# Raw-Bass gated cross-attention plus FP4 MLP kernel: setup ordering between the Vector and Scalar engines around the folded router in acc_ps

A Trainium2 kernel in raw Bass, reviewed for correctness before it was run.

## The reference

~~~python
import numpy as np
import jax
import jax.numpy as jnp
def _softmax(x, axis=-1):
    return jax.nn.softmax(x, axis=axis)
def _gelu(x):
    return jax.nn.gelu(x, approximate=True)
def _silu(x):
    return jax.nn.silu(x)
def _sigmoid(x):
    return jax.nn.sigmoid(x)
def _layernorm(x, axis=-1, eps=1e-05):
    m = jnp.mean(x, axis=axis, keepdims=True)
    v = jnp.var(x, axis=axis, keepdims=True)
    return (x - m) / jnp.sqrt(v + eps)
def _scatter_add(tgt, idx, src, axis=0):
    return tgt.at[idx].add(src)
def _segment_sum(src, seg, n):
    return jax.ops.segment_sum(src, seg, n)
kernel_name = 'mk_flamingo_gated_d1_seqx_r8_09de60'
def setup_inputs(seed: int=0):
    np.random.seed(seed)
    _w = jnp.asarray
    def _rec_inputs():
        import jax
        import jax.numpy as jnp
        _rk = jax.random.key(seed)
        x = -0.000125 + 0.9999 * jax.random.normal(jax.random.fold_in(_rk, 1), (8, 256, 256), jnp.float32)
        _lenS = 256 - jax.random.randint(jax.random.fold_in(_rk, 7), (8,), 0, max(1, 256 // 4) + 1, jnp.int32)
        _lenS2 = 64 - jax.random.randint(jax.random.fold_in(_rk, 8), (8,), 0, max(1, 64 // 4) + 1, jnp.int32)
        _ctx_2048P = jax.random.normal(jax.random.fold_in(_rk, 11), (8, 16, 256), jnp.float32)
        _ctx_2048c = jax.random.dirichlet(jax.random.fold_in(_rk, 511), 0.3 * jnp.ones((16,), jnp.float32), (8, 64))
        _ctx_2048t = jnp.einsum('bsk,bkd->bsd', _ctx_2048c, _ctx_2048P)
        _ctx_2048t = _ctx_2048t * jax.lax.rsqrt(jnp.mean(jnp.square(_ctx_2048t)) + 1e-12) * 0.953939
        ctx_2048 = 0.00222621 + 0.99962 * (_ctx_2048t + 0.3 * jax.random.normal(jax.random.fold_in(_rk, 611), (8, 64, 256), jnp.float32))
        itok_Sx4_0_63 = jax.random.randint(jax.random.fold_in(_rk, 12), (256, 4), 0, 64, jnp.int32)
        _g = jax.random.normal(jax.random.fold_in(_rk, 9001), (2, 1), jnp.float32)
        _g = jnp.sign(_g) * jnp.maximum(jnp.abs(_g), 1.0) + (_g == 0) * 1.0
        g_xattn = _g[0]
        g_ffn = _g[1]
        return (x, ctx_2048, itok_Sx4_0_63, g_xattn, g_ffn)
    x, ctx_2048, itok_Sx4_0_63, g_xattn, g_ffn = _rec_inputs()
    def _L0_xattn_setup():
        import math
        import jax, jax.numpy as jnp
        import numpy as np
        B, S, D, N, K, TOPK = (4, 512, 256, 64, 4, 2)
        key = jax.random.key(seed)
        k0, k1, k2, k3, k4 = jax.random.split(key, 5)
        token_states = jax.random.normal(k0, (B, S, D), dtype=jnp.float32)
        set_states = jax.random.normal(k1, (B, N, D), dtype=jnp.float32)
        desc_router = jax.random.normal(k2, (N, D), dtype=jnp.float32)
        token_to_sets = jax.random.randint(k3, (S, K), 0, N)
        bound = 1.0 / math.sqrt(D)
        W_q = jax.random.uniform(k4, (D, D), jnp.float32, -bound, bound)
        b_q = jnp.zeros((D,), jnp.float32)
        return {'token_states': token_states, 'set_states': set_states, 'desc_router': desc_router, 'W_q': W_q, 'b_q': b_q, 'token_to_sets': token_to_sets}
    _L0_xattn_all = _L0_xattn_setup()
    _L0_xattn_in = {k: v for k, v in _L0_xattn_all.items() if k in ('desc_router', 'W_q', 'b_q')}
    del _L0_xattn_all
    def _L0_ffn_setup():
        import jax, jax.numpy as jnp
        import numpy as np
        BLOCK_SIZE = 32
        HIDDEN_SIZE = 256
        MLP_DIM = 2048
        NVFP4_LUT = jnp.array([0.0, 0.5, 1.0, 1.5, 2.0, 3.0, 4.0, 6.0, 0.0, -0.5, -1.0, -1.5, -2.0, -3.0, -4.0, -6.0], dtype=jnp.float32)
        def dequant_nvfp4(W_packed, scales, block=BLOCK_SIZE):
            N = W_packed.shape[0]
            low = W_packed & 15
            high = W_packed >> 4 & 15
            idx = jnp.stack([low, high], axis=-1).reshape(N, -1)
            vals = NVFP4_LUT[idx]
            K = vals.shape[1]
            vals = vals.reshape(N, K // block, block) * scales[:, :, None]
            return vals.reshape(N, K)
        key = jax.random.key(seed)
        ks = jax.random.split(key, 7)
        x = jax.random.normal(ks[0], (4, 32, HIDDEN_SIZE), dtype=jnp.float32)
        gate_W_packed = jax.random.randint(ks[1], (MLP_DIM, HIDDEN_SIZE // 2), 0, 32, dtype=jnp.int32)
        gate_scales = jax.random.uniform(ks[2], (MLP_DIM, HIDDEN_SIZE // BLOCK_SIZE), dtype=jnp.float32) * 0.1 + 0.001
        up_W_packed = jax.random.randint(ks[3], (MLP_DIM, HIDDEN_SIZE // 2), 0, 32, dtype=jnp.int32)
        up_scales = jax.random.uniform(ks[4], (MLP_DIM, HIDDEN_SIZE // BLOCK_SIZE), dtype=jnp.float32) * 0.1 + 0.001
        down_W_packed = jax.random.randint(ks[5], (HIDDEN_SIZE, MLP_DIM // 2), 0, 32, dtype=jnp.int32)
        down_scales = jax.random.uniform(ks[6], (HIDDEN_SIZE, MLP_DIM // BLOCK_SIZE), dtype=jnp.float32) * 0.1 + 0.001
        return {'x': x, 'gate_W_packed': gate_W_packed, 'gate_scales': gate_scales, 'up_W_packed': up_W_packed, 'up_scales': up_scales, 'down_W_packed': down_W_packed, 'down_scales': down_scales}
    _L0_ffn_all = _L0_ffn_setup()
    _L0_ffn_in = {k: v for k, v in _L0_ffn_all.items() if k in ('gate_W_packed', 'gate_scales', 'up_W_packed', 'up_scales', 'down_W_packed', 'down_scales')}
    del _L0_ffn_all
    return {'x': x, 'ctx_2048': ctx_2048, 'itok_Sx4_0_63': itok_Sx4_0_63, 'g_xattn': g_xattn, 'g_ffn': g_ffn, 'L0_xattn_desc_router': _L0_xattn_in['desc_router'], 'L0_xattn_W_q': _L0_xattn_in['W_q'], 'L0_xattn_b_q': _L0_xattn_in['b_q'], 'L0_ffn_gate_W_packed': _L0_ffn_in['gate_W_packed'], 'L0_ffn_gate_scales': _L0_ffn_in['gate_scales'], 'L0_ffn_up_W_packed': _L0_ffn_in['up_W_packed'], 'L0_ffn_up_scales': _L0_ffn_in['up_scales'], 'L0_ffn_down_W_packed': _L0_ffn_in['down_W_packed'], 'L0_ffn_down_scales': _L0_ffn_in['down_scales']}
def reference(x, ctx_2048, itok_Sx4_0_63, g_xattn, g_ffn, L0_xattn_desc_router, L0_xattn_W_q, L0_xattn_b_q, L0_ffn_gate_W_packed, L0_ffn_gate_scales, L0_ffn_up_W_packed, L0_ffn_up_scales, L0_ffn_down_W_packed, L0_ffn_down_scales):
    import jax
    import jax.numpy as jnp
    def _L0_xattn_ref(token_states, set_states, desc_router, W_q, b_q, token_to_sets):
        import math
        import jax, jax.numpy as jnp
        import numpy as np
        B, S, D, N, K, TOPK = (4, 512, 256, 64, 4, 2)
        batch, seq_len, d = token_states.shape
        num_sets = set_states.shape[1]
        scale = 1.0 / math.sqrt(d)
        q = jnp.einsum('bsd,ed->bse', token_states, W_q) + b_q
        scores = jnp.einsum('bse,ne->bsn', q, desc_router) * scale
        valid = token_to_sets >= 0
        mask = ((token_to_sets[:, :, None] == jnp.arange(num_sets)[None, None, :]) & valid[:, :, None]).any(axis=1)
        neg_inf = jnp.array(-jnp.inf, scores.dtype)
        scores = jnp.where(mask[None, :, :], scores, neg_inf)
        topk_vals, topk_idx = jax.lax.top_k(scores, TOPK)
        b_i = jnp.arange(batch)[:, None, None]
        s_i = jnp.arange(seq_len)[None, :, None]
        scores = jnp.full_like(scores, neg_inf).at[b_i, s_i, topk_idx].set(topk_vals)
        weights = jax.nn.softmax(scores, axis=-1)
        return jnp.einsum('bsn,bnd->bsd', weights, set_states)
    def _L0_ffn_ref(x, gate_W_packed, gate_scales, up_W_packed, up_scales, down_W_packed, down_scales):
        import jax, jax.numpy as jnp
        import numpy as np
        BLOCK_SIZE = 32
        HIDDEN_SIZE = 256
        MLP_DIM = 2048
        NVFP4_LUT = jnp.array([0.0, 0.5, 1.0, 1.5, 2.0, 3.0, 4.0, 6.0, 0.0, -0.5, -1.0, -1.5, -2.0, -3.0, -4.0, -6.0], dtype=jnp.float32)
        def dequant_nvfp4(W_packed, scales, block=BLOCK_SIZE):
            N = W_packed.shape[0]
            low = W_packed & 15
            high = W_packed >> 4 & 15
            idx = jnp.stack([low, high], axis=-1).reshape(N, -1)
            vals = NVFP4_LUT[idx]
            K = vals.shape[1]
            vals = vals.reshape(N, K // block, block) * scales[:, :, None]
            return vals.reshape(N, K)
        B, S, H = x.shape
        xt = x.reshape(B * S, H)
        Wg = dequant_nvfp4(gate_W_packed, gate_scales)
        Wu = dequant_nvfp4(up_W_packed, up_scales)
        Wd = dequant_nvfp4(down_W_packed, down_scales)
        gate = jnp.einsum('th,nh->tn', xt, Wg)
        up = jnp.einsum('th,nh->tn', xt, Wu)
        gelu = jnp.tanh(0.7978845608028654 * (gate + 0.044715 * gate ** 3)) * gate * 0.5 + gate * 0.5
        inter = gelu * up
        out = jnp.einsum('tn,hn->th', inter, Wd)
        return out.reshape(B, S, H)
    x = x + jnp.tanh(g_xattn[0]) * _L0_xattn_ref(_layernorm(x, axis=-1), ctx_2048, L0_xattn_desc_router, L0_xattn_W_q, L0_xattn_b_q, itok_Sx4_0_63)
    x = x + jnp.tanh(g_ffn[0]) * _L0_ffn_ref(_layernorm(x, axis=-1), L0_ffn_gate_W_packed, L0_ffn_gate_scales, L0_ffn_up_W_packed, L0_ffn_up_scales, L0_ffn_down_W_packed, L0_ffn_down_scales)
    return x
_drawn_inputs = setup_inputs
def setup_inputs(seed=0):
    import zlib
    import numpy as np
    out = dict(_drawn_inputs(seed))
    spreads = {'L0_xattn_b_q': (0.0, 0.1)}
    factors = {}
    for name, (base, spread) in spreads.items():
        noise = np.random.default_rng([zlib.crc32(name.encode()), seed]).standard_normal(out[name].shape)
        drawn = base * np.exp(spread * noise) if base else spread * noise
        out[name] = jnp.asarray(drawn.astype(out[name].dtype))
    for name, factor in factors.items():
        out[name] = (out[name] * factor).astype(out[name].dtype)
    return out
~~~

## The kernel before

This version failed with a data race:

~~~text
PsumBankConflict: PSUM bank conflict (core 0): Activation READ(acc_ps) and the earlier DVE READ(acc_ps) both use PSUM bank 5, partitions 0-31, and nothing orders them: the earlier instruction is DVE instruction #29 and engine Activation is only synchronized with DVE instructions through #10. Two engines may not access one 2048-byte PSUM bank within the same 32-partition quadrant at the same time, reads included and whether or not their bytes overlap (here partitions 0-127 on DVE and 0-127 on Activation): the bank is one single-ported RAM per partition and the hardware does not arbitrate. On trn2 the NEFF runs to completion and NRT reports TRAINIUM_NC_ERROR_TYPE_PSUM_COLLISION (NRT_EXEC_COMPLETED_WITH_ERR, code 1004), a colliding read can return corrupted data and a colliding Activation or DVE write is mostly dropped; measured for every pairing of a PE write, an Activation read or write and a DVE read or write in one block, clean across quadrants and across banks. Order the two with a semaphore wait, or put them on different banks. (neuron-cc's scheduler fences such pairs, in a pass concourse does not run; Tile serializes the accesses to each PSUM bank.)
[cut]
~~~

~~~python
from contextlib import ExitStack
import concourse.bass as bass
from concourse import mybir
ALU = mybir.AluOpType
ACT = mybir.ActivationFunctionType
F32 = mybir.dt.float32
F32R = mybir.dt.float32r
F16 = mybir.dt.float16
I32 = mybir.dt.int32
U32 = mybir.dt.uint32
P = 128
LN_EPS = 1e-5
MASKED = -3.0e38
GELU_CUBIC = 0.044715
GELU_SCALE = 0.7978845608028654
FP4_SHIFT = 16384.0
def build_program(
    nc: bass.Bass,
    x: bass.AP,
    ctx_sets: bass.AP,
    token_sets: bass.AP,
    g_xattn: bass.AP,
    g_ffn: bass.AP,
    router: bass.AP,
    w_q: bass.AP,
    b_q: bass.AP,
    gate_packed: bass.AP,
    gate_scales: bass.AP,
    up_packed: bass.AP,
    up_scales: bass.AP,
    down_packed: bass.AP,
    down_scales: bass.AP,
    out: bass.AP,
):
    BATCH, SEQ, D = x.shape
    SETS = ctx_sets.shape[1]
    PICKS = token_sets.shape[1]
    MLP = gate_packed.shape[0]
    KT = D // P
    TILES = BATCH * SEQ // P
    CT = 4
    CHUNKS = TILES // CT
    TOK = CT * P
    HALVES = SEQ // P
    CB = CT // HALVES
    UNITS = MLP // P
    CODES = 3 * D // 2
    WU = 3 * D
    BLK = 32
    SU = WU // BLK
    PG = 2
    PRING = 4
    RING = 4
    SCORE_SCALE = float(D) ** -0.5
    assert KT == 2 and HALVES == 2 and UNITS % RING == 0 and down_packed.shape[0] == D
    AT_STATS, AT_NORM = 1, 3
    AT_OUT = 3
    AT_LN1, AT_SCORES, AT_WEIGHTS, AT_PT, AT_PV = 4, 6, 7, 9, 10
    AT_NORM2, AT_LN2 = 12, 13
    LEAD = 2
    DECODE_LEAD = 3
    x_v = x.rearrange("b (h p) d -> p (b h) d", p=P)
    out_v = out.rearrange("b (h p) d -> p (b h) d", p=P)
    ctx_v = ctx_sets.rearrange("b n d -> n b d")
    with ExitStack() as stack:
        def sb(name, shape, dt=F32):
            return stack.enter_context(nc.sbuf_tensor(name, shape, dt))
        def psum(name, shape):
            return stack.enter_context(nc.psum_tensor(name, shape, F32))
        def sem(name):
            return stack.enter_context(nc.semaphore(name))
        x_sb = sb("x_sb", [P, TILES, D])
        ctx_sb = sb("ctx_sb", [SETS, BATCH, D])
        tok_sb = sb("tok_sb", [P, HALVES, PICKS], I32)
        tok_f = sb("tok_f", [P, HALVES, PICKS])
        router_sb = sb("router_sb", [SETS, D])
        wq_sb = sb("wq_sb", [P, KT, D])
        bq_sb = sb("bq_sb", [P, KT])
        bq_wide = sb("bq_wide", [P, KT, P])
        router_t = sb("router_t", [P, KT, SETS])
        score_w = sb("score_w", [P, KT, SETS])
        iota_i = sb("iota_i", [P, SETS], I32)
        iota_f = sb("iota_f", [P, SETS])
        allowed = sb("allowed", [P, HALVES, SETS])
        score_bias = sb("score_bias", [P, HALVES, SETS])
        gates_in = sb("gates_in", [P, 2])
        gates = sb("gates", [P, 2])
        ident = sb("ident", [P, P])
        minus_half = sb("minus_half", [P, CT])
        stats = sb("stats", [P, CT, 6])
        mean_var = sb("mean_var", [P, CT, 2])
        var_eps = sb("var_eps", [P, CT])
        rstd = sb("rstd", [P, CT])
        normed = sb("normed", [P, CT, D])
        turned = sb("turned", [P, KT, TOK])
        scores = sb("scores", [P, CT, SETS])
        top8 = sb("top8", [P, CT, 8])
        top8_at = sb("top8_at", [P, CT, 8], U32)
        top2_at = sb("top2_at", [P, CT, 2])
        gap = sb("gap", [P, CT])
        second = sb("second", [P, CT])
        total = sb("total", [P, CT])
        inv_total = sb("inv_total", [P, CT])
        w_first = sb("w_first", [P, CT])
        w_second = sb("w_second", [P, CT])
        probs_a = sb("probs_a", [P, CT, SETS])
        probs_b = sb("probs_b", [P, CT, SETS])
        probs = sb("probs", [P, CT, SETS])
        probs_t = sb("probs_t", [SETS, TOK])
        packed = sb("packed", [P, PRING, CODES], I32)
        scales_sb = sb("scales_sb", [P, UNITS, SU])
        code_bits = sb("code_bits", [P, CODES, 2], I32)
        w_nat = sb("w_nat", [P, 2, WU])
        w_hi = sb("w_hi", [P, UNITS, WU], F32R)
        w_lo = sb("w_lo", [P, UNITS, WU], F32R)
        xt_hi = sb("xt_hi", [P, CHUNKS, KT, TOK], F32R)
        xt_lo = sb("xt_lo", [P, CHUNKS, KT, TOK], F32R)
        act = sb("act", [P, 2, TOK])
        act_hi = sb("act_hi", [P, RING, TOK], F32R)
        act_lo = sb("act_lo", [P, 2, TOK], F32R)
        gate_ps = psum("gate_ps", [P, 2, TOK])
        up_ps = psum("up_ps", [P, 2, TOK])
        acc_ps = psum("acc_ps", [P, KT, TOK])
        misc_ps = psum("misc_ps", [P, 2, TOK])
        x_loaded = sem("x_loaded")
        x_rest_loaded = sem("x_rest_loaded")
        ctx_loaded = sem("ctx_loaded")
        router_loaded = sem("router_loaded")
        small_loaded = sem("small_loaded")
        wq_loaded = sem("wq_loaded")
        scales_loaded = sem("scales_loaded")
        packed_loaded = [sem(f"packed_loaded{g}") for g in range(UNITS // PG)]
        stored = sem("stored")
        ident_made = sem("ident_made")
        iota_made = sem("iota_made")
        minus_half_made = sem("minus_half_made")
        setup = sem("setup")
        bq_spread = sem("bq_spread")
        router_turned = sem("router_turned")
        router_copied = sem("router_copied")
        score_w_done = sem("score_w_done")
        score_w_copied = sem("score_w_copied")
        gates_ready = sem("gates_ready")
        mixed = sem("mixed")
        unpacked = sem("unpacked")
        scaled = sem("scaled")
        unit_turned = sem("unit_turned")
        hi_stored = sem("hi_stored")
        lo_stored = sem("lo_stored")
        attn = sem("attn")
        var_ready = sem("var_ready")
        rstd_ready = sem("rstd_ready")
        normed_ready = sem("normed_ready")
        ln1_turned = sem("ln1_turned")
        ln1_copied = sem("ln1_copied")
        scores_done = sem("scores_done")
        scores_read = sem("scores_read")
        gap_ready = sem("gap_ready")
        second_ready = sem("second_ready")
        probs_ready = sem("probs_ready")
        probs_turned = sem("probs_turned")
        probs_copied = sem("probs_copied")
        attended = sem("attended")
        x_updated = sem("x_updated")
        ln2_turned = sem("ln2_turned")
        xt_hi_ready = sem("xt_hi_ready")
        xt_lo_ready = sem("xt_lo_ready")
        gate_done = sem("gate_done")
        up_done = sem("up_done")
        squared = sem("squared")
        cubic_done = sem("cubic_done")
        tanh_done = sem("tanh_done")
        gelu_done = sem("gelu_done")
        inter_done = sem("inter_done")
        inter_hi = sem("inter_hi")
        inter_lo = sem("inter_lo")
        down_done = sem("down_done")
        acc_copied = sem("acc_copied")
        out_turned = sem("out_turned")
        out_ready = sem("out_ready")
        def turned_unit(u):
            return (gate_ps, up_ps, misc_ps)[min(u, LEAD)]
        block = stack.enter_context(nc.Block())
        @block.sync
        def _(sp):
            def load_x(c0, c1, done):
                t = slice(c0 * CT, c1 * CT)
                sp.dma_start(x_sb[:, t, :], x_v[:, t, :]).then_inc(done, 16)
            def load_packed(g):
                at = g * PG % PRING
                ring = slice(at, at + PG)
                units = slice(g * PG * P, (g + 1) * PG * P)
                if g * PG >= PRING:
                    sp.wait_ge(mixed, (g + 1) * PG - PRING)
                for m, src in ((0, gate_packed), (1, up_packed)):
                    sp.dma_start(packed[:, ring, m * P:(m + 1) * P],
                                 src[units, :].rearrange("(u p) j -> p u j", p=P)).then_inc(packed_loaded[g], 16)
                half = P // 2
                for a in range(KT):
                    sp.dma_start(packed[:, ring, 2 * P + a * half:2 * P + (a + 1) * half],
                                 down_packed[a * P:(a + 1) * P, g * PG * half:(g + 1) * PG * half]
                                 .rearrange("p (u j) -> p u j", u=PG)).then_inc(packed_loaded[g], 16)
            load_x(0, 1, x_loaded)
            sp.dma_start(wq_sb[:, :, :], w_q.rearrange("(k p) d -> p k d", p=P)).then_inc(wq_loaded, 16)
            load_packed(0)
            sp.dma_start(ctx_sb[:, :, :], ctx_v).then_inc(ctx_loaded, 16)
            load_packed(1)
            load_x(1, CHUNKS, x_rest_loaded)
            for g in range(PRING // PG, UNITS // PG):
                load_packed(g)
            for b in range(2 * CHUNKS):
                sp.wait_ge(out_ready, b + 1)
                t = slice(b * HALVES, (b + 1) * HALVES)
                sp.dma_start(out_v[:, t, :], x_sb[:, t, :]).then_inc(stored, 16)
            sp.wait_ge(stored, 16 * 2 * CHUNKS)
        @block.gpsimd
        def _(pool):
            pool.memset(ident[:, :], 0.0).then_inc(ident_made, 1)
            pool.iota(iota_i[:, :], [[1, SETS]], base=0, channel_multiplier=0).then_inc(iota_made, 1)
            pool.wait_ge(ident_made, 1)
            pool.affine_select(out=ident[:, :], in_=ident[:, :], compare_op=ALU.not_equal, fill=1.0, base=0,
                               pattern=[[-1, P]], channel_multiplier=1).then_inc(ident_made, 1)
            pool.memset(minus_half[:, :], -0.5).then_inc(minus_half_made, 1)
            def scale_unit(u):
                if u == 0:
                    pool.wait_ge(scales_loaded, 16 * 4)
                pool.wait_ge(unpacked, 2 * (u + 1))
                if u >= 2:
                    pool.wait_ge(unit_turned, u - 1)
                codes = code_bits[:, :, :].rearrange("p c h -> p (c h)").bitcast(F16)
                codes = codes.rearrange("p (b k h) -> p b k h", k=BLK, h=2)[:, :, :, 0]
                w = w_nat[:, u % 2, :].rearrange("p (b k) -> p b k", k=BLK)
                s = scales_sb[:, u, :].unsqueeze(2).to_broadcast([P, SU, BLK])
                pool.tensor_tensor(w, codes, s, ALU.mult).then_inc(scaled, 1)
            def root(n):
                pool.wait_ge(var_ready, n + 1)
                if n == 0:
                    pool.wait_ge(minus_half_made, 1)
                else:
                    pool.wait_ge(normed_ready, n)
                pool.tensor_tensor(rstd[:, :], var_eps[:, :], minus_half[:, :], ALU.pow).then_inc(rstd_ready, 1)
            def low_part(c, n):
                s = c * UNITS + n
                pool.wait_ge(inter_hi, s + 1)
                if c > 0 or n >= 2:
                    pool.wait_ge(down_done, s - 1)
                pool.tensor_tensor(act_lo[:, n % 2, :], act[:, n % 2, :],
                                   act_hi[:, n % RING, :].bitcast(F32), ALU.subtract).then_inc(inter_lo, 1)
            root(0)
            scale_unit(0)
            scale_unit(1)
            root(1)
            scale_unit(2)
            for c in range(CHUNKS):
                for n in range(UNITS):
                    if c == 0 and n + DECODE_LEAD < UNITS:
                        scale_unit(n + DECODE_LEAD)
                    if c + 1 < CHUNKS and n == AT_STATS + 1:
                        root(2 * (c + 1))
                    if c + 1 < CHUNKS and n == AT_PV + 1:
                        root(2 * (c + 1) + 1)
                    low_part(c, n)
        @block.scalar
        def _(sc):
            sc.dma_start(router_sb[:, :], router).then_inc(router_loaded, 16)
            sc.dma_start(tok_sb[:, :, :], token_sets.rearrange("(h p) k -> p h k", p=P)).then_inc(small_loaded, 16)
            sc.dma_start(bq_sb[:, :], b_q.rearrange("(k p) -> p k", p=P), allow_slow_non_contiguous=True).then_inc(small_loaded, 16)
            for i, g in enumerate((g_xattn, g_ffn)):
                sc.dma_start(gates_in[:, i:i + 1],
                             g.rearrange("(a b) -> a b", a=1).to_broadcast([P, 1])).then_inc(small_loaded, 16)
            for m, src in ((0, gate_scales), (1, up_scales)):
                sc.dma_start(scales_sb[:, :, m * D // BLK:(m + 1) * D // BLK],
                             src.rearrange("(u p) b -> p u b", p=P)).then_inc(scales_loaded, 16)
            q = P // BLK
            for a in range(KT):
                at = 2 * D // BLK + a * q
                sc.dma_start(scales_sb[:, :, at:at + q],
                             down_scales[a * P:(a + 1) * P, :].rearrange("p (u b) -> p u b", b=q)).then_inc(scales_loaded, 16)
            sc.wait_ge(router_turned, 1)
            sc.activation(router_t[:, :, :], acc_ps[:, 0, 0:KT * SETS].rearrange("p (k n) -> p k n", k=KT),
                          ACT.Copy).then_inc(router_copied, 1)
            sc.wait_ge(small_loaded, 16 * 4)
            sc.activation(gates[:, :], gates_in[:, :], ACT.Tanh).then_inc(gates_ready, 1)
            sc.wait_ge(score_w_done, 1)
            sc.activation(score_w[:, :, :], acc_ps[:, 1, 0:KT * SETS].rearrange("p (k n) -> p k n", k=KT),
                          ACT.Copy).then_inc(score_w_copied, 1)
            def unit_high(u):
                sc.wait_ge(unit_turned, u + 1)
                for b in range(2):
                    sc.activation(w_hi[:, u, b * WU // 2:(b + 1) * WU // 2], turned_unit(u)[:, b, 0:WU // 2],
                                  ACT.Copy, scale=FP4_SHIFT).then_inc(hi_stored, 1)
            def ln1_out(c):
                sc.wait_ge(ln1_turned, c + 1)
                if c >= 2:
                    sc.wait_ge(out_turned, c - 1)
                for k in range(KT):
                    sc.activation(turned[:, k, :], misc_ps[:, k, :], ACT.Copy).then_inc(ln1_copied, 1)
            def second_weight(c):
                sc.wait_ge(gap_ready, c + 1)
                sc.activation(second[:, :], gap[:, :], ACT.Exp).then_inc(second_ready, 1)
            def probs_out(c):
                sc.wait_ge(probs_turned, c + 1)
                sc.activation(probs_t[:, :], misc_ps[0:SETS, 0, :], ACT.Copy).then_inc(probs_copied, 1)
            def ln2_high(c):
                sc.wait_ge(ln2_turned, c + 1)
                for k in range(KT):
                    sc.activation(xt_hi[:, c, k, :], misc_ps[:, k, :], ACT.Copy).then_inc(xt_hi_ready, 1)
            def acc_out(c):
                sc.wait_ge(down_done, UNITS * (c + 1))
                if c + 1 < CHUNKS:
                    sc.wait_ge(scores_done, c + 2)
                for a in range(KT):
                    sc.activation(turned[:, a, :], acc_ps[:, a, :], ACT.Copy, scale=gates[:, 1:2]).then_inc(acc_copied, 1)
            def square(c, n):
                s = c * UNITS + n
                sc.wait_ge(gate_done, s + 1)
                if c > 0 or n >= 2:
                    sc.wait_ge(inter_lo, s - 1)
                sc.activation(act[:, n % 2, :], gate_ps[:, n % 2, :], ACT.Square).then_inc(squared, 1)
            def tanh(c, n):
                s = c * UNITS + n
                sc.wait_ge(cubic_done, s + 1)
                sc.activation(act[:, n % 2, :], act[:, n % 2, :], ACT.Tanh,
                              scale=GELU_SCALE * GELU_CUBIC).then_inc(tanh_done, 1)
            def high_part(c, n):
                s = c * UNITS + n
                sc.wait_ge(inter_done, s + 1)
                if c > 0 or n >= RING:
                    sc.wait_ge(down_done, s - RING + 1)
                sc.activation(act_hi[:, n % RING, :], act[:, n % 2, :], ACT.Copy).then_inc(inter_hi, 1)
            ln1_out(0)
            unit_high(0)
            second_weight(0)
            probs_out(0)
            unit_high(1)
            ln2_high(0)
            for c in range(CHUNKS):
                for n in range(UNITS):
                    square(c, n)
                    if c == 0 and LEAD <= n + 1 < UNITS:
                        unit_high(n + 1)
                    tanh(c, n)
                    if c + 1 < CHUNKS:
                        if n == AT_LN1:
                            ln1_out(c + 1)
                        if n == AT_WEIGHTS:
                            second_weight(c + 1)
                        if n == AT_PT:
                            probs_out(c + 1)
                        if n == AT_LN2:
                            ln2_high(c + 1)
                    high_part(c, n)
                    if c > 0 and n == 1:
                        acc_out(c - 1)
            acc_out(CHUNKS - 1)
        @block.vector
        def _(dve):
            chain = [0]
            def link(ins):
                chain[0] += 1
                ins.then_inc(attn, 1)
                dve.wait_ge(attn, chain[0])
            def layer_stats(n, c):
                for t in range(CT):
                    i = dve.bn_stats(stats[:, t, :], x_sb[:, c * CT + t, :])
                link(i)
                for t in range(CT):
                    i = dve.bn_aggr(mean_var[:, t, :], stats[:, t, :])
                link(i)
                if n > 0:
                    dve.wait_ge(rstd_ready, n)
                dve.tensor_scalar(var_eps[:, :], mean_var[:, :, 1], LN_EPS, None, ALU.add).then_inc(var_ready, 1)
            def stats_1(c):
                if c == 0:
                    dve.wait_ge(x_loaded, 16)
                else:
                    dve.wait_ge(x_rest_loaded, 16)
                layer_stats(2 * c, c)
            def stats_2(c):
                dve.wait_ge(x_updated, 2 * (c + 1))
                layer_stats(2 * c + 1, c)
            def normalise(n, c):
                dve.wait_ge(rstd_ready, n + 1)
                if n % 2:
                    dve.wait_ge(ln1_turned, c + 1)
                elif n > 0:
                    dve.wait_ge(ln2_turned, c)
                for t in range(CT):
                    i = dve.tensor_scalar(normed[:, t, :], x_sb[:, c * CT + t, :], mean_var[:, t, 0:1],
                                          rstd[:, t:t + 1], ALU.subtract, ALU.mult)
                i.then_inc(normed_ready, 1)
            def pick(c):
                dve.wait_ge(scores_done, c + 1)
                dve.scalar_tensor_tensor(
                    scores[:, :, :].rearrange("p (b h) n -> p b (h n)", h=HALVES),
                    misc_ps[:, 0, 0:CT * SETS].rearrange("p (b m) -> p b m", b=CB), SCORE_SCALE,
                    score_bias[:, :, :].rearrange("p h n -> p (h n)").unsqueeze(1).to_broadcast([P, CB, HALVES * SETS]),
                    ALU.mult, ALU.add).then_inc(scores_read, 1)
                dve.wait_ge(scores_read, c + 1)
                for t in range(CT):
                    i = dve.max(top8[:, t, :], scores[:, t, :])
                link(i)
                if c > 0:
                    dve.wait_ge(second_ready, c)
                dve.tensor_tensor(gap[:, :], top8[:, :, 1], top8[:, :, 0], ALU.subtract).then_inc(gap_ready, 1)
                for t in range(CT):
                    i = dve.max_index(top8_at[:, t, :], top8[:, t, :], scores[:, t, :])
                link(i)
                link(dve.tensor_copy(top2_at[:, :, :], top8_at[:, :, 0:2]))
            def weigh(c):
                dve.wait_ge(second_ready, c + 1)
                link(dve.tensor_scalar(total[:, :], second[:, :], 1.0, None, ALU.add))
                link(dve.reciprocal(inv_total[:, :], total[:, :]))
                if c == 0:
                    dve.wait_ge(gates_ready, 1)
                link(dve.tensor_scalar(w_first[:, :], inv_total[:, :], gates[:, 0:1], None, ALU.mult))
                link(dve.tensor_tensor(w_second[:, :], w_first[:, :], second[:, :], ALU.mult))
                for t in range(CT):
                    dve.tensor_scalar(probs_a[:, t, :], iota_f[:, :], top2_at[:, t, 0:1], w_first[:, t:t + 1],
                                      ALU.is_equal, ALU.mult)
                    i = dve.tensor_scalar(probs_b[:, t, :], iota_f[:, :], top2_at[:, t, 1:2], w_second[:, t:t + 1],
                                          ALU.is_equal, ALU.mult)
                link(i)
                dve.tensor_tensor(probs[:, :, :], probs_a[:, :, :], probs_b[:, :, :], ALU.add).then_inc(probs_ready, 1)
            def tiles(c, b):
                t = c * CT + b * HALVES
                return x_sb[:, t:t + HALVES, :].rearrange("p t d -> p (t d)")
            def add_attention(c):
                dve.wait_ge(attended, c + 1)
                for b in range(2):
                    dve.tensor_tensor(tiles(c, b), misc_ps[:, b, :], tiles(c, b), ALU.add).then_inc(x_updated, 1)
            def ln2_low(c):
                dve.wait_ge(xt_hi_ready, 2 * (c + 1))
                for k in range(KT):
                    dve.tensor_tensor(xt_lo[:, c, k, :], misc_ps[:, k, :], xt_hi[:, c, k, :].bitcast(F32),
                                      ALU.subtract).then_inc(xt_lo_ready, 1)
            def add_output(c):
                dve.wait_ge(out_turned, c + 1)
                for b in range(2):
                    dve.tensor_tensor(tiles(c, b), misc_ps[:, b, :], tiles(c, b), ALU.add).then_inc(out_ready, 1)
            def unpack(u):
                if u % PG == 0:
                    dve.wait_ge(packed_loaded[u // PG], 16 * 4)
                words = packed[:, u % PRING, :]
                dve.scalar_tensor_tensor(words, words, 3, words, ALU.logical_shift_left,
                                         ALU.bitwise_or).then_inc(mixed, 1)
                dve.wait_ge(mixed, u + 1)
                if u > 0:
                    dve.wait_ge(scaled, u)
                for h, up in ((0, 9), (1, 5)):
                    dve.tensor_scalar(code_bits[:, :, h], words, up, 0x8E00, ALU.logical_shift_left,
                                      ALU.bitwise_and).then_inc(unpacked, 1)
            def unit_low(u):
                dve.wait_ge(hi_stored, 2 * (u + 1))
                for b in range(2):
                    part = slice(b * WU // 2, (b + 1) * WU // 2)
                    dve.scalar_tensor_tensor(w_lo[:, u, part], turned_unit(u)[:, b, 0:WU // 2], FP4_SHIFT,
                                             w_hi[:, u, part].bitcast(F32), ALU.mult,
                                             ALU.subtract).then_inc(lo_stored, 1)
            def cubic(c, n):
                s = c * UNITS + n
                dve.wait_ge(squared, s + 1)
                a = act[:, n % 2, :]
                dve.scalar_tensor_tensor(a, a, 1.0 / GELU_CUBIC, gate_ps[:, n % 2, :], ALU.add,
                                         ALU.mult).then_inc(cubic_done, 1)
            def gelu(c, n):
                s = c * UNITS + n
                dve.wait_ge(tanh_done, s + 1)
                a = act[:, n % 2, :]
                dve.scalar_tensor_tensor(a, a, 1.0, gate_ps[:, n % 2, :], ALU.add, ALU.mult).then_inc(gelu_done, 1)
            def times_up(c, n):
                s = c * UNITS + n
                dve.wait_ge(up_done, s + 1)
                dve.wait_ge(gelu_done, s + 1)
                a = act[:, n % 2, :]
                dve.scalar_tensor_tensor(a, a, 0.5, up_ps[:, n % 2, :], ALU.mult, ALU.mult).then_inc(inter_done, 1)
            step = [0]
            def setup_link(ins):
                step[0] += 1
                ins.then_inc(setup, 1)
                dve.wait_ge(setup, step[0])
            stats_1(0)
            dve.wait_ge(small_loaded, 16 * 4)
            dve.tensor_copy(bq_wide[:, :, :], bq_sb[:, :].unsqueeze(2).to_broadcast([P, KT, P])).then_inc(bq_spread, 1)
            setup_link(dve.tensor_copy(tok_f[:, :, :], tok_sb[:, :, :]))
            dve.wait_ge(iota_made, 1)
            setup_link(dve.tensor_copy(iota_f[:, :], iota_i[:, :]))
            normalise(0, 0)
            for k in range(PICKS):
                for h in range(HALVES):
                    pick_k = tok_f[:, h, k:k + 1]
                    if k == 0:
                        i = dve.tensor_scalar(allowed[:, h, :], iota_f[:, :], pick_k, None, ALU.is_equal)
                    else:
                        i = dve.scalar_tensor_tensor(allowed[:, h, :], iota_f[:, :], pick_k, allowed[:, h, :],
                                                     ALU.is_equal, ALU.add)
                setup_link(i)
            setup_link(dve.tensor_scalar(allowed[:, :, :], allowed[:, :, :], 0.5, MASKED, ALU.is_lt, ALU.mult))
            unpack(0)
            dve.wait_ge(score_w_done, 1)
            cb = acc_ps[:, 1, KT * SETS:(KT + 1) * SETS].unsqueeze(1).to_broadcast([P, HALVES, SETS])
            setup_link(dve.scalar_tensor_tensor(score_bias[:, :, :], cb, SCORE_SCALE, allowed[:, :, :],
                                                ALU.mult, ALU.add))
            pick(0)
            unpack(1)
            weigh(0)
            unit_low(0)
            unpack(2)
            add_attention(0)
            stats_2(0)
            unit_low(1)
            normalise(1, 0)
            ln2_low(0)
            for c in range(CHUNKS):
                nxt = c + 1 < CHUNKS
                for n in range(UNITS):
                    cubic(c, n)
                    if c == 0 and LEAD <= n + 1 < UNITS:
                        unit_low(n + 1)
                    gelu(c, n)
                    if nxt and n == AT_SCORES:
                        pick(c + 1)
                    if nxt and n == AT_PV:
                        add_attention(c + 1)
                    if nxt and n == AT_LN2:
                        ln2_low(c + 1)
                    if c > 0 and n == AT_OUT:
                        add_output(c - 1)
                    times_up(c, n)
                    if c == 0 and n + DECODE_LEAD < UNITS:
                        unpack(n + DECODE_LEAD)
                    if nxt and n == AT_STATS:
                        stats_1(c + 1)
                    if nxt and n == AT_NORM:
                        normalise(2 * (c + 1), c + 1)
                    if nxt and n == AT_WEIGHTS:
                        weigh(c + 1)
                    if nxt and n == AT_PV:
                        stats_2(c + 1)
                    if nxt and n == AT_NORM2:
                        normalise(2 * (c + 1) + 1, c + 1)
            add_output(CHUNKS - 1)
        @block.tensor
        def _(pe):
            def turn_router():
                pe.wait_ge(ident_made, 2)
                pe.wait_ge(router_loaded, 16)
                for k in range(KT):
                    i = pe.transpose(acc_ps[:, 0, k * SETS:(k + 1) * SETS], router_sb[:, k * P:(k + 1) * P],
                                     ident[0:SETS, 0:SETS])
                i.then_inc(router_turned, 1)
            def fold_router():
                pe.wait_ge(router_copied, 1)
                pe.wait_ge(wq_loaded, 16)
                for k in range(KT):
                    for e in range(KT):
                        pe.matmul(acc_ps[:, 1, k * SETS:(k + 1) * SETS], wq_sb[:, e, k * P:(k + 1) * P],
                                  router_t[:, e, :], start=(e == 0), stop=(e == KT - 1))
                pe.wait_ge(bq_spread, 1)
                for e in range(KT):
                    i = pe.matmul(acc_ps[:, 1, KT * SETS:(KT + 1) * SETS], bq_wide[:, e, :], router_t[:, e, :],
                                  start=(e == 0), stop=(e == KT - 1))
                i.then_inc(score_w_done, 1)
            def turn_normed(n, done):
                pe.wait_ge(normed_ready, n + 1)
                for k in range(KT):
                    for t in range(CT):
                        i = pe.transpose(misc_ps[:, k, t * P:(t + 1) * P], normed[:, t, k * P:(k + 1) * P], ident[:, :])
                i.then_inc(done, 1)
            def score(c):
                pe.wait_ge(ln1_copied, 2 * (c + 1))
                if c == 0:
                    pe.wait_ge(score_w_copied, 1)
                for t in range(CT):
                    for k in range(KT):
                        i = pe.matmul(misc_ps[:, 0, t * SETS:(t + 1) * SETS], turned[:, k, t * P:(t + 1) * P],
                                      score_w[:, k, :], start=(k == 0), stop=(k == KT - 1))
                i.then_inc(scores_done, 1)
            def turn_probs(c):
                pe.wait_ge(probs_ready, c + 1)
                for t in range(CT):
                    i = pe.transpose(misc_ps[0:SETS, 0, t * P:(t + 1) * P], probs[:, t, :], ident[:, :])
                i.then_inc(probs_turned, 1)
            def attend(c):
                pe.wait_ge(probs_copied, c + 1)
                if c == 0:
                    pe.wait_ge(ctx_loaded, 16)
                for t in range(CT):
                    i = pe.matmul(misc_ps[:, t // 2, (t % 2) * D:(t % 2 + 1) * D], probs_t[:, t * P:(t + 1) * P],
                                  ctx_sb[:, c * CB + t // HALVES, :], start=True, stop=True)
                i.then_inc(attended, 1)
            def turn_unit(u):
                pe.wait_ge(scaled, u + 1)
                for i6 in range(WU // P):
                    b, at = divmod(i6 * P, WU // 2)
                    i = pe.transpose(turned_unit(u)[:, b, at:at + P], w_nat[:, u % 2, i6 * P:(i6 + 1) * P], ident[:, :])
                i.then_inc(unit_turned, 1)
            def unit_copied(u):
                pe.wait_ge(hi_stored, 2 * (u + 1))
                pe.wait_ge(lo_stored, 2 * (u + 1))
            def project(c, n, m, into, done):
                first, last = True, (KT - 1, 2)
                for k in range(KT):
                    w = slice(m * D + k * P, m * D + (k + 1) * P)
                    for j, (wt, xt) in enumerate(((w_hi, xt_hi), (w_hi, xt_lo), (w_lo, xt_hi))):
                        i = pe.matmul(into, wt[:, n, w], xt[:, c, k, :], start=first, stop=(k, j) == last)
                        first = False
                i.then_inc(done, 1)
            def down(c, n):
                s = c * UNITS + n
                pe.wait_ge(inter_hi, s + 1)
                if n == 0 and c > 0:
                    pe.wait_ge(acc_copied, 2 * c)
                for part in range(3):
                    if part == 2:
                        pe.wait_ge(inter_lo, s + 1)
                    for a in range(KT):
                        wt = w_lo if part == 1 else w_hi
                        h = act_lo[:, n % 2, :] if part == 2 else act_hi[:, n % RING, :]
                        i = pe.matmul(acc_ps[:, a, :], wt[:, n, 2 * D + a * P:2 * D + (a + 1) * P], h,
                                      start=(n == 0 and part == 0), stop=(n == UNITS - 1 and part == 2))
                i.then_inc(down_done, 1)
            def turn_output(c):
                pe.wait_ge(acc_copied, 2 * (c + 1))
                for t in range(CT):
                    for a in range(KT):
                        at = (t % 2) * D + a * P
                        i = pe.transpose(misc_ps[:, t // 2, at:at + P], turned[:, a, t * P:(t + 1) * P], ident[:, :])
                i.then_inc(out_turned, 1)
            turn_router()
            fold_router()
            turn_normed(0, ln1_turned)
            turn_unit(0)
            score(0)
            turn_unit(1)
            turn_probs(0)
            attend(0)
            turn_normed(1, ln2_turned)
            for c in range(CHUNKS):
                nxt = c + 1 < CHUNKS
                pe.wait_ge(xt_hi_ready, 2 * (c + 1))
                pe.wait_ge(xt_lo_ready, 2 * (c + 1))
                for n in range(UNITS):
                    s = c * UNITS + n
                    if c == 0:
                        unit_copied(n)
                    if c > 0 or n >= 2:
                        pe.wait_ge(gelu_done, s - 1)
                    project(c, n, 0, gate_ps[:, n % 2, :], gate_done)
                    if c == 0 and n == 0:
                        unit_copied(1)
                    if c > 0 or n >= 2:
                        pe.wait_ge(inter_done, s - 1)
                    project(c, n, 1, up_ps[:, n % 2, :], up_done)
                    if c > 0 and n == AT_OUT:
                        turn_output(c - 1)
                    if nxt and n in (AT_LN1, AT_SCORES, AT_PT, AT_PV, AT_LN2):
                        if c == 0:
                            unit_copied(n + LEAD - 1)
                        if n == AT_LN1:
                            if c > 0:
                                pe.wait_ge(out_ready, 2 * c)
                            turn_normed(2 * (c + 1), ln1_turned)
                        elif n == AT_SCORES:
                            score(c + 1)
                        elif n == AT_PT:
                            turn_probs(c + 1)
                        elif n == AT_PV:
                            attend(c + 1)
                        else:
                            turn_normed(2 * (c + 1) + 1, ln2_turned)
                    if c > 0 or n >= 2:
                        down(*((c, n - 2) if n >= 2 else (c - 1, UNITS + n - 2)))
                    if c == 0 and n + LEAD < UNITS:
                        if n == 0:
                            pe.wait_ge(xt_lo_ready, 2)
                        else:
                            unit_copied(n + LEAD - 1)
                        if n == AT_LN1:
                            pe.wait_ge(ln1_copied, 4)
                        if n == AT_SCORES:
                            pe.wait_ge(scores_read, 2)
                        if n == AT_PT:
                            pe.wait_ge(probs_copied, 2)
                        if n == AT_PV:
                            pe.wait_ge(x_updated, 4)
                        if n == AT_LN2:
                            pe.wait_ge(xt_hi_ready, 4)
                            pe.wait_ge(xt_lo_ready, 4)
                        turn_unit(n + LEAD)
            down(CHUNKS - 1, UNITS - 2)
            down(CHUNKS - 1, UNITS - 1)
            turn_output(CHUNKS - 1)
_INS = ["x", "ctx_2048", "itok_Sx4_0_63", "g_xattn", "g_ffn", "L0_xattn_desc_router", "L0_xattn_W_q", "L0_xattn_b_q",
        "L0_ffn_gate_W_packed", "L0_ffn_gate_scales", "L0_ffn_up_W_packed", "L0_ffn_up_scales",
        "L0_ffn_down_W_packed", "L0_ffn_down_scales"]
_OUTS = [((8, 256, 256), "float32")]
def kernel(**inputs):
    import numpy as _np
    import concourse.bacc as _bacc
    from concourse import mybir as _mybir
    from concourse.bass_utils import run_bass_kernel_spmd as _run
    nc = _bacc.Bacc("TRN2", target_bir_lowering=False, num_devices=1)
    arrays, args = {}, []
    for name in _INS:
        a = _np.ascontiguousarray(inputs[name])
        arrays[f"in_{name}_dram"] = a
        args.append(nc.dram_tensor(f"in_{name}_dram", a.shape, _mybir.dt.from_np(a.dtype), kind="ExternalInput").ap())
    for i, (shape, dtype) in enumerate(_OUTS):
        dt = _mybir.dt.from_np(_np.dtype(dtype))
        args.append(nc.dram_tensor(f"out_{i}_dram", shape, dt, kind="ExternalOutput").ap())
    build_program(nc, *args)
    r = _run(nc, [arrays], core_ids=[0])
    got = tuple(r.results[0][f"out_{i}_dram"] for i in range(len(_OUTS)))
    return got[0]
~~~

## The change

The kernel folds W_q and the router into one score matrix, runs top-2 set attention per 512-token chunk, and overlaps that with an FP4 MLP whose weights are decoded on chip into hi/lo float32r pairs. During setup the Scalar engine copies `score_w` out of `acc_ps` bank 5, and the Vector engine reads the bias row from the same bank to build `score_bias`. The change makes the Vector engine wait for `score_w_copied` instead of `score_w_done`, so that the two reads of that bank follow one another.

~~~diff
--- before.py
+++ after.py
@@ -496,9 +496,9 @@
                                                      ALU.is_equal, ALU.add)
                 setup_link(i)
             setup_link(dve.tensor_scalar(allowed[:, :, :], allowed[:, :, :], 0.5, MASKED, ALU.is_lt, ALU.mult))
             unpack(0)
-            dve.wait_ge(score_w_done, 1)
+            dve.wait_ge(score_w_copied, 1)
             cb = acc_ps[:, 1, KT * SETS:(KT + 1) * SETS].unsqueeze(1).to_broadcast([P, HALVES, SETS])
             setup_link(dve.scalar_tensor_tensor(score_bias[:, :, :], cb, SCORE_SCALE, allowed[:, :, :],
                                                 ALU.mult, ALU.add))
             pick(0)
~~~

## The check

The check is the build for the chip, then a run in the instruction-level simulator with its race detector on. The run must end, and the outputs must be finite and agree with the reference within bounds. The ways it can end:

A. it passes
B. a data race: two accesses to the same memory (SBUF, PSUM or DRAM) that nothing orders, a PSUM bank conflict among them
C. a semaphore race: a wait that different increments can meet, or an increment or clear that is not ordered with a wait and can change what the wait sees
D. deadlock or hang: instructions wait on each other for ever, whether the build finds the cycle, the simulator stops, or the run times out
E. NaN or inf turns up in an output or on the way
F. wrong values: finite, but they differ from the reference by more than the check allows
G. a read of memory that was never written or still holds another tile's data, or an access out of bounds
H. the build refuses the kernel: no space, an operand or instruction that the hardware rules do not allow, or a check of the builder such as low-precision accumulation
I. the chip stops the program with an error

## The review, before the run

**The edited wait.** `acc_ps[:, 1, :]` is bank 5.
- PE writes it in `fold_router` and signals `score_w_done`. ScalarE reads it and increments `score_w_copied`. VectorE now waits for that increment before reading `cb`.
- `score_w_copied` has one increment and two waits at 1 (VectorE, and PE in `score(0)`), so the counts match.
- ScalarE reaches the copy through `router_turned`, `small_loaded` and `score_w_done`. `score_w_done` needs `bq_spread`, which VectorE issues well before the new wait. There is no cycle.
- The next writer of bank 5 is `down(0, 0)`. It sits behind `inter_hi`, which follows VectorE's `inter_done`, so it comes after the `cb` read.

The reported conflict is closed.

**The packed-code ring (least trusted).** `packed` has four slots and groups of two units.
- SP refills with `sp.wait_ge(mixed, (g + 1) * PG - PRING)`. For g=2 this is `mixed >= 2`, and the DMAs then write slots 0 and 1.
- The readers are in `unpack(u)`. The in-place `scalar_tensor_tensor(words, words, 3, words, ...)` carries `.then_inc(mixed, 1)`. After it, two `tensor_scalar(code_bits[:, :, h], words, up, 0x8E00, ...)` instructions read `words` again and increment `unpacked`.
- Unit 1 uses slot 1. Its mix brings `mixed` to 2 and releases SP, while both `tensor_scalar` reads of slot 1 are still to come. They may even be held by `dve.wait_ge(scaled, 1)`.
- SP has by then only issued about a dozen asynchronous DMAs, so it is already parked on this wait.
- The g=2 DMA write of `packed[:, 0:2, 0:128]` is therefore ordered with VectorE only through unit 1's mix. Nothing orders it with the reads of `packed[:, 1, :]`.
- Slot 0 is safe, because unit 0's reads precede unit 1's mix. The same gap recurs for every g ≥ 2, on the second unit of each group.
- A sufficient wait would be `unpacked >= 2 * ((g + 1) * PG - PRING)`.
- The earlier run stopped at `score_bias`, which precedes `pick(0)` and `unpack(1)`, so it never reached this point.

**FP4 decode numerics.** The mix forms `w | (w << 3)`. The low nibble at shift 9 is right: bits 0–2 go to 9–11 and the sign reaches bit 15. For the high nibble at shift 5, mixed bits 4–6 are `w4|w1`, `w5|w2`, `w6|w3`. For w=2, the mixed value is 18, and `(18 << 5) & 0x8E00` is 0x0200. That decodes to 0.5 where the reference high nibble is 0. The values would also be wrong, but only a run that finishes would show it.

**Checked and found safe.**
- `misc_ps` in setup: `turn_normed` → `ln1_out` → `score` → `pick` → `turn_probs` is chained by `ln1_copied`, `scores_done` and `probs_ready`.
- Weight staging banks: ScalarE reads first, and VectorE's `unit_low` waits for `hi_stored >= 2 * (u + 1)`.
- `code_bits`: rewritten only after `scaled >= u`. `w_nat`: two slots, guarded by `unit_turned >= u - 1`.
- `var_eps` and `rstd`: guarded by `rstd_ready` and `normed_ready`.
- `gap`, `second`, `probs` and `probs_t`: each reuse follows its consumer's semaphore.
- DMA counts: four increments of 16 on `small_loaded`, `scales_loaded` and each `packed_loaded[g]`, each waited at 64.
- Space: about 211,080 bytes per partition, under the roughly 208 KiB that the Trainium skill's SBUF page gives as usable. PSUM uses exactly eight banks. The earlier version built with the same shapes.
- Masked scores: -3.0e38 stays finite and Exp gives 0 when all four picks coincide.

The first fault in time should be the unordered DMA refill against VectorE's reads of `packed`. The decode error lies behind it.

Chances: A 3%, B 87%, C 1%, D 1%, E 1%, F 5%, G 1%, H 1%, I 0%.

Forecast: B

## The result

The version failed with a data race.

~~~text
RaceCondition: Single-core race (core 0)
READ(packed) without proper synchronization with prior op WRITE(packed) that updates packed_loaded2 to 16, but this READ only waited on packed_loaded2 >= 0. The prior op is SDMA packets on HWDGE queue of SP (qSPDynamicHW) engines 0,1,2,3,4,5,6,7,8,9,10,11,12,13,14,15 (#12 on engine 0).
Prior Instruction I-65 :  SP DMACopy wait:S[mixed]>=2 out=[dt.int32@packed_set:[[1536, 128], [384, 2], [1, 128]]] in=[dt.int32@in_L0_ffn_gate_W_packed_dram_set+65536:[[128, 128], [16384, 2], [1, 128]]] queue=qSPDynamicHW mode=Copy oob_is_err=True cce_op=AluOpType.bypass single_packet=False ant_dge_precooked=True  update:S[packed_loaded2]+=16
Current Instruction I-1076 : DVE TensorScalarPtr wait:S[scaled]>=1 out=[dt.int32@code_bits_set:[[768, 128], [2, 384]]] in=[dt.int32@packed_set+384:[[1536, 128], [1, 384]], 9, 36352] op0=AluOpType.logical_shift_left reverse0=False op1=AluOpType.bitwise_and reverse1=False apply_transpose=False is_tensor_scalar_addr=False is_scalar_tensor_tensor=False is_tensor_tensor_scan=False negate_second_output=False  update:S[unpacked]++1
~~~

## The repair

A later version passed the same check. Against the failing version:

~~~diff
--- before.py
+++ after.py
@@ -13,6 +13,7 @@
 MASKED = -3.0e38
 GELU_CUBIC = 0.044715
 GELU_SCALE = 0.7978845608028654
+FP4_MASK = 0x8E008E00 - (1 << 32)
 FP4_SHIFT = 16384.0
 def build_program(
     nc: bass.Bass,
@@ -109,7 +110,8 @@
         probs_t = sb("probs_t", [SETS, TOK])
         packed = sb("packed", [P, PRING, CODES], I32)
         scales_sb = sb("scales_sb", [P, UNITS, SU])
-        code_bits = sb("code_bits", [P, CODES, 2], I32)
+        high_codes = sb("high_codes", [P, CODES], I32)
+        code_bits = sb("code_bits", [P, CODES], I32)
         w_nat = sb("w_nat", [P, 2, WU])
         w_hi = sb("w_hi", [P, UNITS, WU], F32R)
         w_lo = sb("w_lo", [P, UNITS, WU], F32R)
@@ -141,7 +143,7 @@
         score_w_done = sem("score_w_done")
         score_w_copied = sem("score_w_copied")
         gates_ready = sem("gates_ready")
-        mixed = sem("mixed")
+        lined_up = sem("lined_up")
         unpacked = sem("unpacked")
         scaled = sem("scaled")
         unit_turned = sem("unit_turned")
@@ -191,7 +193,7 @@
                 ring = slice(at, at + PG)
                 units = slice(g * PG * P, (g + 1) * PG * P)
                 if g * PG >= PRING:
-                    sp.wait_ge(mixed, (g + 1) * PG - PRING)
+                    sp.wait_ge(unpacked, (g + 1) * PG - PRING)
                 for m, src in ((0, gate_packed), (1, up_packed)):
                     sp.dma_start(packed[:, ring, m * P:(m + 1) * P],
                                  src[units, :].rearrange("(u p) j -> p u j", p=P)).then_inc(packed_loaded[g], 16)
@@ -224,11 +226,10 @@
             def scale_unit(u):
                 if u == 0:
                     pool.wait_ge(scales_loaded, 16 * 4)
-                pool.wait_ge(unpacked, 2 * (u + 1))
+                pool.wait_ge(unpacked, u + 1)
                 if u >= 2:
                     pool.wait_ge(unit_turned, u - 1)
-                codes = code_bits[:, :, :].rearrange("p c h -> p (c h)").bitcast(F16)
-                codes = codes.rearrange("p (b k h) -> p b k h", k=BLK, h=2)[:, :, :, 0]
+                codes = code_bits[:, :].bitcast(F16).rearrange("p (b k) -> p b k", k=BLK)
                 w = w_nat[:, u % 2, :].rearrange("p (b k) -> p b k", k=BLK)
                 s = scales_sb[:, u, :].unsqueeze(2).to_broadcast([P, SU, BLK])
                 pool.tensor_tensor(w, codes, s, ALU.mult).then_inc(scaled, 1)
@@ -438,18 +439,22 @@
                 dve.wait_ge(out_turned, c + 1)
                 for b in range(2):
                     dve.tensor_tensor(tiles(c, b), misc_ps[:, b, :], tiles(c, b), ALU.add).then_inc(out_ready, 1)
+            bits = [0]
             def unpack(u):
                 if u % PG == 0:
                     dve.wait_ge(packed_loaded[u // PG], 16 * 4)
                 words = packed[:, u % PRING, :]
-                dve.scalar_tensor_tensor(words, words, 3, words, ALU.logical_shift_left,
-                                         ALU.bitwise_or).then_inc(mixed, 1)
-                dve.wait_ge(mixed, u + 1)
+                def then(ins):
+                    bits[0] += 1
+                    ins.then_inc(lined_up, 1)
+                    dve.wait_ge(lined_up, bits[0])
+                then(dve.tensor_scalar(high_codes[:, :], words, 0xF0, 12, ALU.bitwise_and, ALU.logical_shift_left))
+                then(dve.scalar_tensor_tensor(words, words, 0xF, high_codes[:, :], ALU.bitwise_and, ALU.bitwise_or))
+                then(dve.scalar_tensor_tensor(words, words, 3, words, ALU.logical_shift_left, ALU.bitwise_or))
                 if u > 0:
                     dve.wait_ge(scaled, u)
-                for h, up in ((0, 9), (1, 5)):
-                    dve.tensor_scalar(code_bits[:, :, h], words, up, 0x8E00, ALU.logical_shift_left,
-                                      ALU.bitwise_and).then_inc(unpacked, 1)
+                dve.tensor_scalar(code_bits[:, :], words, 9, FP4_MASK, ALU.logical_shift_left,
+                                  ALU.bitwise_and).then_inc(unpacked, 1)
             def unit_low(u):
                 dve.wait_ge(hi_stored, 2 * (u + 1))
                 for b in range(2):
~~~

## Which parts matter

Each of these was run through the same check:

- only the part of the repair at lines 16 to 16 (from `FP4_SHIFT = 16384.0`) of the failing version: failed with a data race, as before
- only the part of the repair at lines 112 to 112 (from `code_bits = sb("code_bits", [P, CODES, 2], I32)`) of the failing version: was refused by the build ("IndexError: too many indices for AP: access pattern is 2-dimensional, but 3 were indexed /   line 713, in kernel: build_program(nc, *args) /   line 217, in build_program: @block.gpsimd")
- only the part of the repair at lines 194 to 194 (from `sp.wait_ge(mixed, (g + 1) * PG - PRING)`) of the failing version: failed with a data race, as before
- only the part of the repair at lines 227 to 231 (from `pool.wait_ge(unpacked, 2 * (u + 1))`) of the failing version: was refused by the build ("ValueError: Input dims and shape must have the same length. input_dims = [["p"], ["b", "k"]], input_shape = [128, 384, 4] /   line 711, in kernel: build_program(nc, *args) /   line 216, in build_program: @block.gpsimd")
- the repair without its part at lines 227 to 231 (from `pool.wait_ge(unpacked, 2 * (u + 1))`) of the failing version: was refused by the build ("IndexError: too many indices for AP: access pattern is 2-dimensional, but 3 were indexed /   line 718, in kernel: build_program(nc, *args) /   line 218, in build_program: @block.gpsimd")

## Why

**The fault.** `packed` has four slots and is refilled two units at a time. The refill is gated by `sp.wait_ge(mixed, (g + 1) * PG - PRING)`. In `unpack`, `mixed` is incremented by the in-place `scalar_tensor_tensor`, which is the first of three instructions to read the slot. The two reads in `dve.tensor_scalar(code_bits[:, :, h], words, up, 0x8E00, ...)` come later, and the gate does not cover them.

**How the message arises.**
- For g=2 the threshold is 3 * 2 - 4 = 2. Unit 0's mix and unit 1's mix meet it.
- SP has 12 DMAs ahead of this wait, none of them behind another wait, so it can be waiting here early.
- The prior instruction has `wait:S[mixed]>=2` and `update:S[packed_loaded2]+=16`. Its source offset 65536 is row 512, where unit 4 begins. It writes 128 columns of slots 0 and 1.
- The current instruction reads `packed_set+384`. `CODES` is 384, so that is slot 1. With `wait:S[scaled]>=1` and the operands 9 and 36352 (0x8E00), it is the first `tensor_scalar` of unit 1.
- That read follows unit 1's mix, the increment that released SP. In the detector's order the DMA write came first. The next wait on `packed_loaded2` is in `unpack(4)`, hence "only waited on packed_loaded2 >= 0".

The missing order is refill after read. A wait for `packed_loaded2` before the read would be the wrong cure, since the slot would then hold unit 5's codes.

**What the repair does.** Two of its changes remove the race together:
- SP now waits on `unpacked` at line 194.
- `unpack` ends in one `tensor_scalar` that increments `unpacked` once per unit. It is the last reader of `words`.

For group g the slots were last used by units 2g-4 and 2g-3, and the threshold 2g-2 now means both have been fully read. This is a real ordering, so it cures the race.

**What the part runs decide.** Line 194 alone still failed with a data race. In the failing version `unpacked` rises twice per unit, so a threshold of 2 is met by unit 0 alone. The semaphore name is not enough without the matching count. Line 16 alone only defines a constant and changes nothing.

The changed `code_bits` shape and its view in `scale_unit` are refused when either is applied without the other. Those refusals say nothing about the race. The `unpack` hunk has no run of its own.

**What is unrelated.** `FP4_MASK`, `high_codes`, the new `code_bits` shape and the masking steps rewrite the decode; they touch the race in that they let one `tensor_scalar` per unit write both codes. The old form let low-nibble bits leak into the high code: w=2 gives 18, and `(18 << 5) & 0x8E00` is 0x0200, where the high nibble is 0. By arithmetic that is a second fault. No run shown reached a comparison with the old decode.

The edited `score_w_copied` wait is not involved. The bank conflict is no longer reported, and the repair leaves that line alone.

**Smallest race fix, not run:** `sp.wait_ge(unpacked, 2 * ((g + 1) * PG - PRING))`. With the old decode it would probably expose wrong values next.

**Not settled:** whether VectorE was actually stalled on `scaled` when the DMA landed, and how large the decode error would have been.

## On a chip

Yes, it can do harm: if the refill lands before unit 1's reads, unit 1's gate weights are decoded from unit 5's unmixed words, and no error need be raised. This rests on the code and on the Trainium skill's architecture overview, which says that engines synchronise only through semaphores; whether the DMA would win on a real chip is not shown.

## The review in hindsight

The review was right, and it named the exact pair before the run: the g=2 refill against unit 1's `tensor_scalar` reads of slot 1. The deciding step was to ask which instruction is the last reader of `words`, instead of accepting that SP waits on some VectorE semaphore. It then put numbers in: "Its mix brings `mixed` to 2 and releases SP, while both `tensor_scalar` reads of slot 1 are still to come."

Its proposed wait carried the factor of two that `unpacked` needs at two increments per unit. The run of line 194 alone, which lacks that factor, still failed with a data race. It also separated the race from the high-nibble error and ranked the two correctly in time, noting that only a run that finishes would show the decode error. The repair later rewrote that decode as well. No step of the review was contradicted by the result.

## What to carry to other kernels

When a ring slot is handed back to a DMA, find the last instruction that reads the slot and check that the release semaphore's awaited increment is made there or on a later compute instruction of that engine, not at the slot's first or in-place step ahead of that read. Recompute the threshold whenever the semaphore is changed: the same expression against a counter that rises twice per unit releases the slot too early, and the run of the wait line alone still failed with a data race. If several engines read the slot, check the last read on each of them. A race reported as a read after a write may really be a refill that came too soon. Once one reported conflict is fixed, trace on past the point where the old run stopped.
